# A change to a kernel

A Trainium2 kernel in raw Bass. Each change is traced through the code before it is run; then its result is given, and at the end why.

## The inputs

From the reference program:

~~~python
kernel_name = 'mk_vit_tower_cls_d1_tok_img768_r4_ffe6b0'
~~~

The reference program's inputs, by name, type and shape:

~~~text
x: float32 [8, 3, 128, 128]
cls_tok: float32 [1, 1, 192]
L0_tok_W: float32 [768, 192]
L0_tok_b: float32 [192]
L0_tok_positions: float32 [1, 192, 14, 14]
L0_tok_cls_embedding: float32 [1, 1, 192]
L0_attn_Wqr: float32 [192, 192]
L0_attn_Wqi: float32 [192, 192]
L0_attn_Wkr: float32 [192, 192]
L0_attn_Wki: float32 [192, 192]
L0_attn_Wv: float32 [192, 192]
L0_ffn_attn_q: float32 [4, 192, 768]
L0_ffn_attn_k: float32 [4, 192, 768]
L0_ffn_attn_v: float32 [4, 192, 768]
L0_ffn_attn_o: float32 [4, 768, 192]
L0_ffn_ffn_wi: float32 [4, 192, 768]
L0_ffn_ffn_wo: float32 [4, 768, 192]
L0_ffn_ln1: float32 [4, 192]
L0_ffn_ln2: float32 [4, 192]
L0_ffn_ln_f: float32 [192]
L0_ffn_rel_emb: float32 [32, 12]
L0_ffn_gate_w: float32 [2, 192, 8]
L0_ffn_moe_w1: float32 [2, 8, 192, 768]
L0_ffn_moe_w2: float32 [2, 8, 768, 192]
~~~

## The kernel

This version passes the check below. Parts that the changes do not touch are left out, as marked.

~~~python
from contextlib import ExitStack
import numpy as _np
import concourse.bass as bass
from concourse import mybir
ALU = mybir.AluOpType
ACT = mybir.ActivationFunctionType
AX_X = mybir.AxisListType.X
F32 = mybir.dt.float32
F32R = mybir.dt.float32r
U32 = mybir.dt.uint32
I32 = mybir.dt.int32
B, S = 8, 66
PATCHES = 64
D, TAIL = 192, 64
HALF_B = B // 2
NT = HALF_B * S
H, DK = 12, 64
HC, DC = 12, 16
F = 768
KT = F // 128
LAYERS, EXPERTS = 4, 8
MOE_LAYERS = (1, 3)
PATCH_K = 768 // 128
HG = H // 2
RT, RTN = 3, NT // 3
EPS_LN, EPS_RMS = 1e-5, 1e-6
WC = 3 * 2 * D
SMALL_LOADS = 3 * 3 + 2 * len(MOE_LAYERS) + 1
NVEC = 3 + 2 * LAYERS + 1
def blocks_of(layer):
    return 1 + (EXPERTS if layer in MOE_LAYERS else 0)
def stages():
    def y(hf, layer, blk):
        yield ("y_tail", hf, layer, blk)
        yield ("y_main", hf, layer, blk)
    def o(hf, layer):
        yield ("o_tail", hf, layer)
        yield ("o_main", hf, layer)
        yield ("fold", hf, layer, "o")
    def split_block(layer, blk):
        yield ("split", None, "w1", layer, blk)
        yield ("split", None, "w2", layer, blk)
    yield ("bias", 0)
    for name in ("emb", "mean"):
        for hf in range(2):
            yield (name, hf, "tokens") if name == "mean" else (name, hf)
    yield ("squares", 0, "complex")
    yield ("norm", 0, "complex", 0)
    yield ("squares", 1, "complex")
    yield ("norm", 1, "complex", 0)
    yield ("scale", 0, "complex", 0)
    yield ("scale", 1, "complex", 0)
    for i in range(3):
        yield ("split", None, "qkv", 0, i)
    for part in range(3):
        yield ("cproj", 0, part)
    for b in range(HALF_B):
        yield ("cscores", 0, b)
        if b < 3:
            yield ("cproj", 1, b)
    yield ("croot", 0)
    for b in range(HALF_B):
        yield ("cscores", 1, b)
    yield ("croot", 1)
    yield ("cexp", 0, 0)
    yield ("cexp", 0, 1)
    yield ("cvals", 0)
    yield ("cexp", 0, 2)
    yield ("ctp", 0, 0)
    yield ("cexp", 0, 3)
    yield ("cvals", 1)
    yield ("ctp", 0, 1)
# ... lines 73 to 98 left out
        last = blocks_of(layer) - 1
# ... lines 100 to 226 left out
    def __init__(self):
        self.n = 0
    def next(self):
        self.n += 1
        return self.n
def vit_tower(nc, patches, tok_w, pos, vecs, wcomplex, wvc, sign, onehot, rel_emb,
              attn_q, attn_k, attn_v, attn_o, ffn_wi, ffn_wo, gate_w, moe_w1, moe_w2, out):
    with ExitStack() as ctx:
        def sb(name, shape, dt=F32):
            return ctx.enter_context(nc.sbuf_tensor(name, shape, dt))
        def sem(name):
            return ctx.enter_context(nc.semaphore(name))
        hT = sb("hT", [128, 2, B * S])
# ... lines 240 to 251 left out
        bias = sb("bias", [S, H, S])
# ... lines 253 to 259 left out
        vec = sb("vec", [128, 2, NVEC])
# ... lines 261 to 273 left out
        with nc.sbuf_tensor("cq_late", [128, 3, 3, NT], F32) as cq_late, \
                nc.sbuf_tensor("vc", [S, B, HC // 2, 3, DC], F32) as vc, \
                nc.sbuf_tensor("csq", [S, 2, 2, 3, 2 * S], F32) as csq, \
                nc.sbuf_tensor("probT_late", [S, 2, HG, S], F32) as probT_late:
# ... lines 278 to 282 left out
        CWB_AT = HALF_B * F
        def cwb_of(hf, e):
            at = hf * CWB_AT + e * NT
            return cwb[:, at:at + NT]
        patch_sb = cwb[:, HALF_B * F:B * F].rearrange("p (k n) -> p k n", k=PATCH_K)
        tokw_sb = cwb[:, 0:2 * F].rearrange("p (k n) -> p k n", k=PATCH_K)
        spare = [0, 2 * D, 2 * D + 2 * S, 2 * D + 2 * S + H, 2 * D + 2 * S + H + 2 * PATCHES]
        wvc_sb, oneh_sb, rel_sb, posT = [cwb[:, B * D + i:B * D + j] for i, j in zip(spare, spare[1:])]
        wvc_sb = wvc_sb.rearrange("p (a n) -> p a n", a=2)
        oneh_sb, rel_sb = oneh_sb[0:32], rel_sb[0:32]
        posT = posT.rearrange("p (a n) -> p a n", a=2)
        prob_late = cwb[0:S, B * F - HALF_B * H * S:B * F].rearrange("p (b h n) -> p b h n", b=HALF_B, h=H)
        wcx = [w1[1][:, :, :, :].rearrange("p x a n -> p (x a n)")[:, 0:2 * WC].rearrange("p (a n) -> p a n", a=2),
               w2[1][:, :, :].rearrange("p k n -> p (k n)")[:, 0:2 * WC].rearrange("p (a n) -> p a n", a=2)]
        rawcx = raw[:, :, :].rearrange("p s n -> p (s n)")[:, 0:2 * WC].rearrange("p (a n) -> p a n", a=2)
        qk_flat = qk[:, :, :, :].rearrange("p a k n -> p (a k n)")
        cq = [qk_flat[:, 0:9 * NT].rearrange("p (g m n) -> p g m n", g=3, m=3), cq_late]
        probTs = [probT, probT_late]
        def banks(name, n):
            return [ctx.enter_context(nc.psum_tensor(f"{name}{i}", [128, 512], F32)) for i in range(n)]
        pa = banks("pa", 3)
        pd = banks("pd", 3)
        ps = banks("ps", 2)
        in_tok, in_bias, in_small, in_cx = sem("in_tok"), sem("in_bias"), sem("in_small"), sem("in_cx")
        raw_loaded = [sem("raw_loaded0"), sem("raw_loaded1")]
        cx_hi, cx_split = sem("cx_hi"), sem("cx_split")
        chunk_hi = sem("chunk_hi")
        chunk_split = sem("chunk_split")
        pool_step, dve_step = sem("pool_step"), sem("dve_step")
        consts_ready = sem("consts_ready")
        a_full, a_free = sem("a_full"), sem("a_free")
        d_full, d_free = sem("d_full"), sem("d_free")
        s_full, s_free = sem("s_full"), sem("s_free")
        h1_ready = sem("h1_ready")
        sq_ready, rs_ready, x_ready = sem("sq_ready"), sem("rs_ready"), sem("x_ready")
        csq_free = sem("csq_free")
# ... lines 319 to 327 left out
        FFN = [(layer, blk) for layer in range(LAYERS) for blk in range(blocks_of(layer))]
        def ffn_no(layer, blk):
            return FFN.index((layer, blk))
        def chunk_source(kind, layer, i):
            if kind == "qkv":
                return (attn_q, attn_k, attn_v)[i][layer]
            if kind == "o":
                return attn_o[layer]
            if i == 0:
                return (ffn_wi if kind == "w1" else ffn_wo)[layer]
            return (moe_w1 if kind == "w1" else moe_w2)[MOE_LAYERS.index(layer), i - 1]
        def rows_in(kind):
            return kind in ("qkv", "w1")
        def chunks_until(kind, layer, i):
            return chunks.index((kind, layer, i)) + 1
        A_GROUPS = {"cproj": 3, "cscores": 2, "ctp": 2, "qk": 2 * KT, "v": 2, "pv": 2, "hid": KT, "cwb": EXPERTS}
        D_GROUPS = {"emb": 2, "mean": 1, "norm": 1, "scale": 1, "cvals": HALF_B, "cpv": 1, "pv": 1,
                    "o_tail": 1, "o_main": 1, "fold": 1, "logits": 1, "y_tail": 1, "y_main": 1}
        def groups_after(table, stage):
            return sum(table.get(x[0], 0) for x in order[:order.index(stage) + 1])
        def x_ready_after(stage):
            return sum(x[0] == "scale" and x[2] in ("complex", "ln1", "ln2") for x in order[:order.index(stage) + 1])
        def hid_split_after(y_stage):
            hid = ("hid",) + y_stage[1:]
            return 2 * sum(x[0] == "hid" for x in order[:order.index(hid) + 1])
        def probs(u):
            return prob_late[:, u - HALF_B] if HALF_B <= u < B else prob[:, u % HALF_B]
        def chunk_places(c):
            kind, layer, i = chunks[c]
            slot = raw[:, c % 2, :]
            if rows_in(kind):
                w = wqkv[:, :, i] if kind == "qkv" else w1[ffn_no(layer, i) % 2]
                return slot.rearrange("p (a n) -> p a n", a=2), w[:, 0], w[:, 1]
            w = wo if kind == "o" else w2[ffn_no(layer, i) % 2]
            return slot[:, 0:KT * D].rearrange("p (k n) -> p k n", k=KT), w[:, :, 0:D], w[:, :, D:2 * D]
        block = ctx.enter_context(nc.Block())
        @block.sync
        def _(sp):
            sp.dma_start(oneh_sb, onehot).then_inc(in_bias, 16)
            sp.dma_start(rel_sb, rel_emb).then_inc(in_bias, 16)
            sp.dma_start(tokw_sb[:, :, 0:D], tok_w.rearrange("(k p) n -> p k n", p=128)).then_inc(in_tok, 16)
            sp.dma_start(tokw_sb[:, :, D:256], tok_w.rearrange("(k p) n -> p k n", p=128)[:, :, 128:D]).then_inc(in_tok, 16)
            sp.dma_start(patch_sb, patches.rearrange("(k p) n -> p k n", p=128)).then_inc(in_tok, 16)
            sp.dma_start(rawcx[:, 0, :], wcomplex[0:128]).then_inc(in_cx, 16)
            sp.dma_start(rawcx[0:TAIL, 1, :], wcomplex[128:D]).then_inc(in_cx, 16)
            sp.dma_start(rawcx[TAIL:128, 1, :], wcomplex[128:D]).then_inc(in_cx, 16)
            sp.wait_ge(cx_split, 1)
            for c, (kind, layer, i) in enumerate(chunks):
                if c >= 2:
                    sp.wait_ge(chunk_split, c - 1)
                src = chunk_source(kind, layer, i)
                slot = raw[:, c % 2, :]
                if rows_in(kind):
                    dst = slot.rearrange("p (a n) -> p a n", a=2)
                    sp.dma_start(dst[:, 0, :], src[0:128]).then_inc(raw_loaded[c % 2], 16)
                    sp.dma_start(dst[0:TAIL, 1, :], src[128:D]).then_inc(raw_loaded[c % 2], 16)
                    sp.dma_start(dst[TAIL:128, 1, :], src[128:D]).then_inc(raw_loaded[c % 2], 16)
                else:
                    sp.dma_start(slot[:, 0:KT * D].rearrange("p (k n) -> p k n", k=KT),
                                 src.rearrange("(k p) n -> p k n", p=128)).then_inc(raw_loaded[c % 2], 16)
            for hf in range(2):
                sp.wait_ge(out_ready, hf + 1)
                cols = slice(hf * NT, (hf + 1) * NT)
                sp.dma_start(out[0:128, cols], hT[:, 0, cols]).then_inc(out_done, 16)
                sp.dma_start(out[128:D, cols], hT[0:TAIL, 1, cols]).then_inc(out_done, 16)
            sp.wait_ge(out_done, 64)
        @block.gpsimd
        def _(pool):
            steps, chunk_no, subs, muls = Tally(), Tally(), Tally(), Tally()
            def diagonal(dst, base):
                return nc.gpsimd.affine_select(out=dst[:, :], in_=dst[:, :], compare_op=ALU.not_equal, fill=1.0,
                                               base=base, pattern=[[-1, 128]], channel_multiplier=1)
            def done(ins):
                ins.then_inc(pool_step, 1)
                pool.wait_ge(pool_step, steps.next())
            nc.gpsimd.memset(mean_w[:, :], 1.0 / D)
            done(nc.gpsimd.memset(exponent[:, :], -0.5))
            done(nc.gpsimd.memset(ident[:, :], 0.0))
            done(diagonal(ident, 0))
            done(nc.gpsimd.memset(fold[:, :], 0.0))
            done(diagonal(fold, 0))
            done(diagonal(fold, TAIL))
            diagonal(fold, -TAIL).then_inc(consts_ready, 1)
            for e in range(EXPERTS):
                ins = nc.gpsimd.memset(iota[:, e:e + 1], float(e))
            ins.then_inc(consts_ready, 1)
            def low_parts():
                c = chunk_no.next() - 1
                kind, layer, i = chunks[c]
                pool.wait_ge(chunk_hi, c + 1)
                src, hi, lo = chunk_places(c)
                if not rows_in(kind):
                    done(nc.gpsimd.tensor_tensor(lo[:, :, TAIL:], src[:, :, 0:128], hi[:, :, 0:128].bitcast(F32), ALU.subtract))
                    src, hi, lo = src[:, :, 128:], hi[:, :, 128:], lo[:, :, 0:TAIL]
                nc.gpsimd.tensor_tensor(lo, src, hi.bitcast(F32), ALU.subtract).then_inc(chunk_split, 1)
            def sub_max():
                u = subs.next() - 1
                p, m = probs(u), mx[:, u % B]
                pool.wait_ge(max_ready, u + 1)
                nc.gpsimd.tensor_tensor(p, p, m.unsqueeze(2).to_broadcast([S, H, S]), ALU.subtract).then_inc(sub_ready, 1)
            def scale_probs():
                u = muls.next() - 1
                p, r = probs(u), rc[:, u % B]
                pool.wait_ge(rcp_ready, u + 1)
                nc.gpsimd.tensor_tensor(p, p, r.unsqueeze(2).to_broadcast([S, H, S]), ALU.mult).then_inc(prob_ready, 1)
            def inverse_root(stage):
                pool.wait_ge(d_free, groups_after(D_GROUPS, stage))
                nc.gpsimd.tensor_tensor(rs[:, stage[1], :], var[:, :], exponent[:, :], ALU.pow).then_inc(rs_ready, 1)
            nc.gpsimd.memset(vc[:, :, :, :, :], 0.0).then_inc(consts_ready, 1)
            pool.wait_ge(cx_hi, 1)
            nc.gpsimd.tensor_tensor(wcx[1], rawcx, wcx[0].bitcast(F32), ALU.subtract).then_inc(cx_split, 1)
            for stage in order:
# ... lines 440 to 456 left out
        def _(pe):
            a_no, d_no, s_no, sq_no, rs_no, cacc_no = (Tally() for _ in range(6))
            def next_bank(banks, tally, free):
                g, n = tally.next() - 1, len(banks)
                if g >= n:
                    pe.wait_ge(free, g - n + 1)
                return banks[g % n]
            def bank_a():
                return next_bank(pa, a_no, a_free)
            def bank_d():
                return next_bank(pd, d_no, d_free)
            def bank_s():
                return next_bank(ps, s_no, s_free)
            def mm(out_ap, lhsT, rhs, first, last):
                return nc.tensor.matmul(out_ap, lhsT, rhs, start=first, stop=last)
            def product(out_ap, pairs, full):
                for n, (lhsT, rhs) in enumerate(pairs):
                    last = mm(out_ap, lhsT, rhs, n == 0, n == len(pairs) - 1)
                last.then_inc(full, 1)
            def split_pairs(w_hi, w_lo, x, cols):
                return [(w_hi[:, 0, cols], x[:, 0]), (w_hi[:, 0, cols], x[:, 1]), (w_lo[:, 0, cols], x[:, 0]),
                        (w_hi[:, 1, cols], x[:, 2]), (w_lo[:, 1, cols], x[:, 2])]
            def column_sums(src, full):
                product(bank_d()[:, 0:NT], [(mean_w[:, :], src[:, 0, :]), (mean_w[0:TAIL, :], src[0:TAIL, 1, :])], full)
            def out_pairs(w, x, part):
                pairs = []
                for k in range(KT):
                    if part == "tail":
                        pairs += [(w[:, k, 128:256], x[:, 0, k]), (w[:, k, 128:256], x[:, 1, k])]
                    else:
                        pairs += [(w[:, k, 0:128], x[:, 0, k]), (w[:, k, 0:128], x[:, 1, k]), (w[:, k, 256:384], x[:, 0, k])]
                return pairs
            def half_cols(hf):
                return slice(hf * NT, (hf + 1) * NT)
            def transposes(u, g, bank, full):
                for j in range(HG):
                    last = nc.tensor.transpose(bank[0:S, j * S:(j + 1) * S], probs(u)[:, g * HG + j, :], ident[0:S, 0:S])
                last.then_inc(full, 1)
            def values(u, g, bank, ready):
                pe.wait_ge(a_free, ready)
                for j in range(HG):
                    h = g * HG + j
                    at = DK * (h % 2)
                    last = mm(bank[at:at + DK, (h // 2) * S:(h // 2 + 1) * S], vtok[0:S, u % B, h * DK:(h + 1) * DK],
                              probT[:, g, j, :], True, True)
                if g == 1:
                    last.then_inc(d_full, 1)
            waiting = []
            def context(u):
                pe.wait_ge(prob_ready, u + 1)
                if len(waiting) == 2:
                    values(*waiting.pop(0))
                transposes(u, 0, bank_a(), a_full)
                flush()
                bank = bank_d()
                waiting.append((u, 0, bank, a_no.n))
                transposes(u, 1, bank_a(), a_full)
                waiting.append((u, 1, bank, a_no.n))
            def flush():
                while waiting:
                    values(*waiting.pop(0))
            pe.wait_ge(in_bias, 32)
            for stage in order:
                name, hf = stage[0:2]
                if name in D_GROUPS and name != "pv":
                    flush()
                if name == "bias":
                    for k in range(S):
                        if k in (0, 42):
                            bank = bank_s()
                        at = (k % 42) * H
                        last = mm(bank[0:S, at:at + H], oneh_sb[:, S - 1 - k:2 * S - 1 - k], rel_sb, True, True)
                        if k in (41, S - 1):
                            last.then_inc(s_full, 1)
                elif name == "emb":
                    if hf == 0:
                        pe.wait_ge(in_tok, 48)
                        pe.wait_ge(in_small, 16 * SMALL_LOADS)
                        pe.wait_ge(consts_ready, 2)
                    for a in range(2):
                        cols = slice(hf * HALF_B * PATCHES, (hf + 1) * HALF_B * PATCHES)
                        product(bank_d()[:, 0:HALF_B * PATCHES],
                                [(tokw_sb[:, k, a * 128:(a + 1) * 128], patch_sb[:, k, cols]) for k in range(PATCH_K)], d_full)
                elif name == "mean":
                    pe.wait_ge(d_free, groups_after(D_GROUPS, ("emb", hf) if stage[2] == "tokens" else ("cpv", hf, HALF_B - 1)))
                    column_sums(hT[:, :, half_cols(hf)], d_full)
                elif name == "norm":
                    pe.wait_ge(sq_ready, sq_no.next())
                    bank = bank_d()
                    for r in range(RT):
                        cols = slice(r * RTN, (r + 1) * RTN)
                        mm(bank[0:RTN, r:r + 1], sq[:, 0, cols], mean_w[:, 0:1], True, False)
                        last = mm(bank[0:RTN, r:r + 1], sq[0:TAIL, 1, cols], mean_w[0:TAIL, 0:1], False, True)
                    last.then_inc(d_full, 1)
                elif name == "scale":
                    pe.wait_ge(rs_ready, rs_no.next())
                    bank = bank_d()
                    for r in range(RT):
                        last = mm(bank[:, r * RTN:(r + 1) * RTN], rs[:, hf, r:r + 1].to_broadcast([RTN, 128]),
                                  ident[0:RTN, 0:RTN], True, True)
                    last.then_inc(d_full, 1)
                elif name == "cproj":
                    if stage[2] == 0:
                        pe.wait_ge(x_ready, x_ready_after(("scale", hf, "complex", 0)))
                        if hf == 0:
                            pe.wait_ge(cx_split, 1)
                    for m in range(3 * stage[2], 3 * stage[2] + 3):
                        product(bank_a()[:, 0:NT], split_pairs(wcx[0], wcx[1], xs[hf], slice(m * 128, (m + 1) * 128)), a_full)
                elif name == "cvals":
                    for b in range(HALF_B):
                        cols = slice(b * S, (b + 1) * S)
                        product(bank_d()[0:S, 0:D], [(xn[hf][:, 0, cols], wvc_sb[:, 0, :]),
                                                     (xn[hf][0:TAIL, 1, cols], wvc_sb[0:TAIL, 1, :])], d_full)
                elif name == "cscores":
                    b = stage[2]
                    if b == 0:
                        pe.wait_ge(a_free, groups_after(A_GROUPS, ("cproj", hf, 2)))
                    cols = slice(b * S, (b + 1) * S)
                    for first, bank, full in ((0, bank_s, s_full), (2, bank_a, a_full)):
                        pair = [bank(), bank()]
                        for j in range(3):
                            for g in range(2):
# ... lines 579 to 587 left out
                elif name == "cpv":
                    u = hf * HALF_B + stage[2]
                    pe.wait_ge(a_free, groups_after(A_GROUPS, ("ctp",) + stage[1:]))
                    bank = bank_d()
                    for a in range(2):
                        for odd in range(2):
                            for c in range(4):
                                q = 4 + c % 2 if a else c
                                h = 2 * q + odd
                                last = mm(bank[32 * c:32 * c + 32, a * S:(a + 1) * S], vc[:, u, q, odd:odd + 2, :],
                                          probTs[u % 2][:, h // HG, h % HG, :], odd == 0, odd == 1)
                    last.then_inc(d_full, 1)
                elif name == "qk":
                    layer = stage[2]
                    pe.wait_ge(x_ready, x_ready_after(("scale", hf, "ln1", layer)))
                    flush()
                    for i in range(2):
# ... lines 605 to 682 left out
        def _(act):
            a_no, s_no, pair_no, subs, hid_no, diff_no, chunk_no = (Tally() for _ in range(7))
            loads = [0, 0]
            def bank_a():
                g = a_no.next() - 1
                act.wait_ge(a_full, g + 1)
                return pa[g % len(pa)]
            def copy_a(dst, sign=None):
                src = bank_a()[:, 0:NT]
                if sign is None:
                    nc.scalar.activation(dst, src, ACT.Copy).then_inc(a_free, 1)
                else:
                    nc.scalar.activation(dst, src, ACT.Identity, scale=sign).then_inc(a_free, 1)
            def copy_transposed(g):
                src = bank_a()[0:S, 0:HG * S].rearrange("p (h n) -> p h n", h=HG)
                nc.scalar.activation(probT[:, g], src, ACT.Copy).then_inc(a_free, 1)
            def exps():
                u = subs.next() - 1
                act.wait_ge(sub_ready, u + 1)
                nc.scalar.activation(probs(u), probs(u), ACT.Exp).then_inc(exp_ready, 1)
            def high_part():
                c = chunk_no.next() - 1
                kind, layer, i = chunks[c]
                loads[c % 2] += 48 if rows_in(kind) else 16
                act.wait_ge(raw_loaded[c % 2], loads[c % 2])
                if kind == "qkv" and layer:
                    act.wait_ge(a_full, groups_after(A_GROUPS, ("v", 1, layer - 1, HALF_B - 1)))
                elif kind == "o" and layer:
                    act.wait_ge(d_full, groups_after(D_GROUPS, ("o_main", 1, layer - 1)))
                elif kind in ("w1", "w2") and ffn_no(layer, i) == 1:
                    act.wait_ge(a_full, groups_after(A_GROUPS, ("cproj", 1, 2)))
                elif kind == "w1" and ffn_no(layer, i) >= 2:
                    act.wait_ge(a_full, groups_after(A_GROUPS, ("hid", 1) + FFN[ffn_no(layer, i) - 2]))
                elif kind == "w2" and ffn_no(layer, i) >= 2:
                    act.wait_ge(d_full, groups_after(D_GROUPS, ("y_main", 1) + FFN[ffn_no(layer, i) - 2]))
                src, hi, lo = chunk_places(c)
                nc.scalar.activation(hi, src, ACT.Copy).then_inc(chunk_hi, 1)
            def squares(stage, at):
                hf, kind = stage[1:3]
                source = [x for x in order[:at] if x[0] in ("mean", "scale", "fold") and x[1] == hf][-1]
                before = [x for x in order[:at] if x[0] == "norm"]
                act.wait_ge(d_free, groups_after(D_GROUPS, source))
                if before:
                    act.wait_ge(d_full, groups_after(D_GROUPS, before[-1]))
                src = xn[hf][:, :, :] if kind in ("complex", "encoder") else hT[:, :, hf * NT:(hf + 1) * NT]
                nc.scalar.activation(sq[:, :, :], src, ACT.Square).then_inc(sq_ready, 1)
            for dst, src in ((vec, vecs), (posT, pos), (wvc_sb, wvc)):
                act.dma_start(dst[:, 0, :], src[0:128]).then_inc(in_small, 16)
                act.dma_start(dst[0:TAIL, 1, :], src[128:D]).then_inc(in_small, 16)
                act.dma_start(dst[TAIL:128, 1, :], src[128:D]).then_inc(in_small, 16)
            act.dma_start(sgn[:, :], sign).then_inc(in_small, 16)
            for m in range(len(MOE_LAYERS)):
                act.dma_start(gate[:, m, 0, :], gate_w[m, 0:128]).then_inc(in_small, 16)
                act.dma_start(gate[0:TAIL, m, 1, :], gate_w[m, 128:D]).then_inc(in_small, 16)
            act.wait_ge(in_cx, 48)
            nc.scalar.activation(wcx[0], rawcx, ACT.Copy).then_inc(cx_hi, 1)
            for at, stage in enumerate(order):
                name, hf = stage[0:2]
                if name == "cproj":
                    if hf == 0 and stage[2] == 0:
                        act.wait_ge(in_small, 16 * SMALL_LOADS)
                    for j in range(3):
                        copy_a(cq[hf][:, stage[2], j, :], sgn[:, 0:1] if stage[2] == 2 else None)
                elif name == "squares":
                    squares(stage, at)
                elif name == "mean" and stage[2] == "encoder":
                    act.wait_ge(d_free, groups_after(D_GROUPS, ("cpv", hf, HALF_B - 1)))
                    nc.scalar.activation(h1T[:, :, hf * NT:(hf + 1) * NT], hT[:, :, hf * NT:(hf + 1) * NT], ACT.Copy).then_inc(h1_ready, 1)
                elif name == "cscores":
                    for pair in range(2):
                        n = pair_no.next() - 1
                        if n >= 2:
                            act.wait_ge(csq_free, n - 1)
                        for g in range(2):
                            if pair == 0:
                                k = s_no.next() - 1
                                act.wait_ge(s_full, 2 + k + 1)
                                bank, free = ps[k % 2], s_free
                            else:
# ... lines 762 to 764 left out
                elif name == "croot":
                    for b in range(HALF_B):
                        u = hf * HALF_B + b
                        act.wait_ge(csq_free, 2 * (u + 1))
                        nc.scalar.activation(probs(u), probs(u), ACT.Sqrt, scale=1.0 / DC).then_inc(sqrt_ready, 1)
                elif name == "cexp":
                    exps()
                elif name == "ctp":
                    u = hf * HALF_B + stage[2]
                    for g in range(2):
                        src = bank_a()[0:S, 0:HG * S].rearrange("p (j n) -> p j n", j=HG)
                        nc.scalar.activation(probTs[u % 2][:, g], src, ACT.Copy).then_inc(a_free, 1)
                elif name == "scores_end" or name == "scores" and stage[3]:
                    exps()
                elif name == "v":
                    layer, b = stage[2:4]
                    if b == 0 and layer - 1 in MOE_LAYERS:
                        act.wait_ge(d_free, groups_after(D_GROUPS, ("y_main", hf, layer - 1, EXPERTS)))
                    for n in range(2):
                        nc.scalar.activation(vtok[0:S, hf * HALF_B + b, n * F // 2:(n + 1) * F // 2], bank_a()[0:S, 0:F // 2],
# ... lines 785 to 809 left out
        def _(dve):
            d_no, s_no, steps, maxes, sums = (Tally() for _ in range(5))
            hid_no, eg_no, cacc_no, norms = (Tally() for _ in range(4))
            def done(ins):
                ins.then_inc(dve_step, 1)
                dve.wait_ge(dve_step, steps.next())
            def bank_d():
                g = d_no.next() - 1
                dve.wait_ge(d_full, g + 1)
                return pd[g % len(pd)]
            def bank_s():
                g = s_no.next() - 1
                dve.wait_ge(s_full, g + 1)
                return ps[g % 2]
            def half(t, hf):
                return t[:, :, hf * NT:(hf + 1) * NT]
            def max_of(u):
                nc.vector.tensor_reduce(mx[:, u % B], probs(u), AX_X, ALU.max).then_inc(max_ready, 1)
            def sum_of():
                u = sums.next() - 1
                dve.wait_ge(exp_ready, u + 1)
                done(nc.vector.tensor_reduce(rc[:, u % B], probs(u), AX_X, ALU.add))
                nc.vector.reciprocal(rc[:, u % B], rc[:, u % B]).then_inc(rcp_ready, 1)
            def split_x(hf):
                x, z = xn[hf], xs[hf]
                done(nc.vector.tensor_copy(z[:, 0:3:2, :], x[:, :, :]))
                nc.vector.tensor_tensor(z[:, 1, :], x[:, 0, :], z[:, 0, :].bitcast(F32), ALU.subtract)
                nc.vector.tensor_tensor(z[TAIL:128, 2, :], x[TAIL:128, 1, :], z[TAIL:128, 2, :].bitcast(F32),
                                        ALU.subtract).then_inc(x_ready, 1)
            def norm(hf, kind):
                centered = kind in ("complex", "encoder")
                n = norms.next() - 1
                if n:
                    dve.wait_ge(rs_ready, n)
                nc.vector.tensor_scalar(var[:, :], bank_d()[0:RTN, 0:RT], EPS_LN if centered else EPS_RMS, None,
                                        ALU.add).then_inc(d_free, 1)
            def scale(hf, kind, layer):
# ... lines 847 to 859 left out
                for a in range(2):
                    ins = nc.vector.scalar_tensor_tensor(out=xn[hf][:, a, :], in0=h[:, a, :], scalar=vec[:, a, w_no:w_no + 1],
                                                         in1=bank[:, 0:NT], op0=ALU.mult, op1=ALU.mult)
                ins.then_inc(d_free, 1)
                dve.wait_ge(d_free, d_no.n)
                if kind == "final":
                    nc.vector.tensor_tensor(h, xn[hf][:, :, :], half(h1T, hf), ALU.add).then_inc(out_ready, 1)
                else:
                    split_x(hf)
            def router(hf):
                bank = bank_d()
                nc.vector.tensor_copy(lg[:, :, :], bank[0:RTN, 0:RT * EXPERTS].rearrange("p (r e) -> p r e", r=RT)).then_inc(d_free, 1)
                dve.wait_ge(d_free, d_no.n)
                for r in range(RT):
                    ins = nc.vector.max(top[:, r, :], lg[:, r, :])
# ... lines 875 to 879 left out
                done(nc.vector.tensor_copy(topf[:, :, :], topi[:, :, :]))
                dve.wait_ge(eg_ready, eg_no.next())
                done(nc.vector.tensor_scalar(gsc[:, :, 2:3], gsc[:, :, 1:2], 1.0, None, ALU.add))
                done(nc.vector.reciprocal(gsc[:, :, 3:4], gsc[:, :, 2:3]))
# ... lines 884 to 887 left out
                done(ins)
                nc.vector.tensor_tensor(cw[:, hf, :, :], cw[:, hf, :, :], lg[:, :, :], ALU.add).then_inc(cw_ready, 1)
            def add_part(bank, dst, weight, first, last=False):
                if weight is None:
                    if first:
                        ins = nc.vector.tensor_copy(dst, bank[:, 0:NT])
                    else:
                        ins = nc.vector.tensor_tensor(dst, bank[:, 0:NT], dst, ALU.add)
                    ins.then_inc(d_free, 1)
                    dve.wait_ge(d_free, d_no.n)
                    return
                nc.vector.tensor_tensor(rt[:, :], bank[:, 0:NT], weight, ALU.mult).then_inc(d_free, 1)
                dve.wait_ge(d_free, d_no.n)
                ins = nc.vector.tensor_tensor(dst, dst, rt[:, :], ALU.add)
                if last:
                    ins.then_inc(cacc_ready, 1)
                    dve.wait_ge(cacc_ready, cacc_no.next())
                else:
                    done(ins)
            for stage in order:
                name, hf = stage[0:2]
                if name == "bias":
                    for k0, k1 in ((0, 42), (42, S)):
                        bank = bank_s()
                        nc.vector.tensor_copy(bias[:, :, k0:k1], bank[0:S, 0:(k1 - k0) * H].rearrange("p (k h) -> p h k", h=H)).then_inc(s_free, 1)
                elif name == "emb":
                    if hf == 0:
                        dve.wait_ge(in_small, 16 * SMALL_LOADS)
                        dve.wait_ge(consts_ready, 2)
                    h = half(hT, hf)
                    for a in range(2):
                        bank = bank_d()
                        hb = h[:, a, :].rearrange("p (b s) -> p b s", b=HALF_B)
                        nc.vector.tensor_copy(hb[:, :, 0:2], vec[:, a, 0:2].unsqueeze(1).to_broadcast([128, HALF_B, 2]))
                        nc.vector.scalar_tensor_tensor(out=hb[:, :, 2:S], in0=bank[:, 0:HALF_B * PATCHES].rearrange("p (b s) -> p b s", b=HALF_B),
                                                       scalar=vec[:, a, 2:3], in1=posT[:, a, :].unsqueeze(1).to_broadcast([128, HALF_B, PATCHES]),
                                                       op0=ALU.add, op1=ALU.add).then_inc(d_free, 1)
                elif name == "mean":
                    h = half(hT, hf)
                    dve.wait_ge(d_free, d_no.n)
                    bank = bank_d()
                    for a in range(2):
                        ins = nc.vector.scalar_tensor_tensor(out=xn[hf][:, a, :], in0=bank[:, 0:NT], scalar=-1.0, in1=h[:, a, :],
                                                             op0=ALU.mult, op1=ALU.add)
                    ins.then_inc(d_free, 1)
                    dve.wait_ge(d_free, d_no.n)
                elif name == "norm":
                    norm(hf, stage[2])
                elif name == "scale":
                    scale(hf, *stage[2:])
                elif name == "cvals":
                    if hf == 0:
                        dve.wait_ge(consts_ready, 3)
                    for b in range(HALF_B):
                        bank = bank_d()
                        nc.vector.tensor_copy(vc[:, hf * HALF_B + b, :, 0:3:2, :],
                                              bank[0:S, 0:D].rearrange("p (q x c) -> p q x c", q=HC // 2, x=2)).then_inc(d_free, 1)
                elif name == "cscores":
                    u = hf * HALF_B + stage[2]
                    heads = probs(u).rearrange("p (j g) n -> p g j n", g=4)
                    for pair in range(2):
                        if pair == 0:
                            dve.wait_ge(s_free, 2 + 2 * (u + 1))
                        else:
                            dve.wait_ge(a_free, groups_after(A_GROUPS, stage))
                        c = csq[:, pair]
                        nc.vector.tensor_tensor(heads[:, 2 * pair:2 * pair + 2], c[:, :, :, 0:S], c[:, :, :, S:2 * S],
                                                ALU.add).then_inc(csq_free, 1)
                    s_no.n += 2
                elif name == "croot":
                    for b in range(HALF_B):
                        u = maxes.next() - 1
                        dve.wait_ge(sqrt_ready, u + 1)
                        max_of(u)
                elif name == "cexp":
                    sum_of()
                elif name == "cpv":
                    h = half(hT, hf)[:, :, stage[2] * S:(stage[2] + 1) * S]
                    nc.vector.tensor_tensor(h, bank_d()[:, 0:2 * S].rearrange("p (a n) -> p a n", a=2), h, ALU.add).then_inc(d_free, 1)
                elif name == "scores":
                    b = stage[3]
                    u = maxes.next() - 1
                    if stage[2] or hf:
                        dve.wait_ge(a_full, groups_after(A_GROUPS, ("pv", 1 - hf, stage[2] - (1 - hf), b)))
                    for g in range(2):
                        heads = slice(g, H, 2)
                        nc.vector.tensor_tensor(prob[:, b, heads, :], bank_s()[0:S, 0:HG * S].rearrange("p (h n) -> p h n", h=HG),
                                                bias[:, heads, :], ALU.add).then_inc(s_free, 1)
                    dve.wait_ge(s_free, s_no.n)
                    max_of(u)
                    if b:
# ... lines 979 to 1008 left out
_INS = ["patches", "tok_w", "pos", "vecs", "wcomplex", "wvc", "sign", "onehot", "rel_emb",
        "attn_q", "attn_k", "attn_v", "attn_o", "ffn_wi", "ffn_wo", "gate_w", "moe_w1", "moe_w2"]
def _relative_buckets():
    up = _np.array([n if n < 8 else 8 + sum(n >= edge for edge in (12, 16, 23, 32, 46, 64, 91)) for n in range(S)])
    return {d: (16 if d > 0 else 0) + int(up[abs(d)]) for d in range(1 - S, S)}
def kernel(**inputs):
# ... lines 1015 to 1022 left out
    onehot = _np.zeros((32, 2 * S), _np.float32)
# ... lines 1024 to 1043 left out
    for name in _INS:
        a = _np.ascontiguousarray(arrays[name])
        feed[f"in_{name}_dram"] = a
        args.append(nc.dram_tensor(f"in_{name}_dram", a.shape, mybir.dt.from_np(a.dtype), kind="ExternalInput").ap())
    args.append(nc.dram_tensor("out_dram", (D, B * S), mybir.dt.float32, kind="ExternalOutput").ap())
# ... lines 1049 to 1052 left out
~~~

## The check

Each version is built for the chip and then run in the instruction-level simulator with its race detector on. The run must end, and the outputs must be finite and agree with the reference within bounds. A version can fail by a data race, a semaphore race, a deadlock, NaN or inf, wrong values, a read of memory that it has not written, or a refusal by the build. The simulator fills memory that was never written with NaN and refuses most reads of bytes that still belong to an earlier tile. The race detector takes semaphore waits and drains, with what follows from them, as order. Queue order serves between TensorE's matmuls and transposes, except in the row-tile case below; on another engine it does not order a compute instruction's write after an earlier compute instruction's read, whatever the distance. It also counts as data races, when nothing orders them, two engines on one PSUM bank and 32-partition quadrant, reads included; two matmuls from different row tiles of one tiling mode into one bank and quadrant; and two Pool instructions in which different Q7 cores both read or both write the same 16 partitions, the cores being counted from each operand's start partition. A wait on an engine's compute instruction covers its earlier compute instructions. Most reads of SBUF or PSUM bytes last written under another tensor's name are refused, padding included.

## Change 1, to the kernel above

~~~diff
--- before.py
+++ after.py
@@ -25,7 +25,9 @@
 RT, RTN = 3, NT // 3
 EPS_LN, EPS_RMS = 1e-5, 1e-6
 WC = 3 * 2 * D
-SMALL_LOADS = 3 * 3 + 2 * len(MOE_LAYERS) + 1
+VEC_LOADS = 2 * 3
+SMALL_LOADS = 3 + 2 * len(MOE_LAYERS) + 1
+BIAS_KEYS = ((0, 18), (18, 42), (42, S))
 NVEC = 3 + 2 * LAYERS + 1
 def blocks_of(layer):
     return 1 + (EXPERTS if layer in MOE_LAYERS else 0)
@@ -40,24 +42,31 @@
     def split_block(layer, blk):
         yield ("split", None, "w1", layer, blk)
         yield ("split", None, "w2", layer, blk)
-    yield ("bias", 0)
-    for name in ("emb", "mean"):
-        for hf in range(2):
-            yield (name, hf, "tokens") if name == "mean" else (name, hf)
+    yield ("cls", 0)
+    yield ("bias", 0, 0)
+    yield ("emb", 0, 0)
+    yield ("emb", 0, 1)
+    yield ("emb", 1, 0)
+    yield ("mean", 0, "tokens")
     yield ("squares", 0, "complex")
+    yield ("emb", 1, 1)
     yield ("norm", 0, "complex", 0)
+    yield ("mean", 1, "tokens")
     yield ("squares", 1, "complex")
+    yield ("bias", 0, 1)
+    yield ("scale", 0, "complex", 0)
     yield ("norm", 1, "complex", 0)
-    yield ("scale", 0, "complex", 0)
-    yield ("scale", 1, "complex", 0)
+    yield ("bias", 0, 2)
     for i in range(3):
         yield ("split", None, "qkv", 0, i)
     for part in range(3):
         yield ("cproj", 0, part)
     for b in range(HALF_B):
         yield ("cscores", 0, b)
-        if b < 3:
-            yield ("cproj", 1, b)
+        if b == 0:
+            yield ("scale", 1, "complex", 0)
+        else:
+            yield ("cproj", 1, b - 1)
     yield ("croot", 0)
     for b in range(HALF_B):
         yield ("cscores", 1, b)
@@ -303,7 +312,8 @@
         pa = banks("pa", 3)
         pd = banks("pd", 3)
         ps = banks("ps", 2)
-        in_tok, in_bias, in_small, in_cx = sem("in_tok"), sem("in_bias"), sem("in_small"), sem("in_cx")
+        in_tok, in_bias, in_small, in_cx = [sem("in_tok0"), sem("in_tok1")], sem("in_bias"), sem("in_small"), sem("in_cx")
+        in_vec = sem("in_vec")
         raw_loaded = [sem("raw_loaded0"), sem("raw_loaded1")]
         cx_hi, cx_split = sem("cx_hi"), sem("cx_split")
         chunk_hi = sem("chunk_hi")
@@ -341,7 +351,7 @@
         def chunks_until(kind, layer, i):
             return chunks.index((kind, layer, i)) + 1
         A_GROUPS = {"cproj": 3, "cscores": 2, "ctp": 2, "qk": 2 * KT, "v": 2, "pv": 2, "hid": KT, "cwb": EXPERTS}
-        D_GROUPS = {"emb": 2, "mean": 1, "norm": 1, "scale": 1, "cvals": HALF_B, "cpv": 1, "pv": 1,
+        D_GROUPS = {"emb": 1, "mean": 1, "norm": 1, "scale": 1, "cvals": HALF_B, "cpv": 1, "pv": 1,
                     "o_tail": 1, "o_main": 1, "fold": 1, "logits": 1, "y_tail": 1, "y_main": 1}
         def groups_after(table, stage):
             return sum(table.get(x[0], 0) for x in order[:order.index(stage) + 1])
@@ -363,11 +373,11 @@
         block = ctx.enter_context(nc.Block())
         @block.sync
         def _(sp):
-            sp.dma_start(oneh_sb, onehot).then_inc(in_bias, 16)
-            sp.dma_start(rel_sb, rel_emb).then_inc(in_bias, 16)
-            sp.dma_start(tokw_sb[:, :, 0:D], tok_w.rearrange("(k p) n -> p k n", p=128)).then_inc(in_tok, 16)
-            sp.dma_start(tokw_sb[:, :, D:256], tok_w.rearrange("(k p) n -> p k n", p=128)[:, :, 128:D]).then_inc(in_tok, 16)
-            sp.dma_start(patch_sb, patches.rearrange("(k p) n -> p k n", p=128)).then_inc(in_tok, 16)
+            sp.dma_start(tokw_sb[:, :, 0:D], tok_w.rearrange("(k p) n -> p k n", p=128)).then_inc(in_tok[0], 16)
+            sp.dma_start(tokw_sb[:, :, D:256], tok_w.rearrange("(k p) n -> p k n", p=128)[:, :, 128:D]).then_inc(in_tok[0], 16)
+            for hf in range(2):
+                cols = slice(hf * HALF_B * PATCHES, (hf + 1) * HALF_B * PATCHES)
+                sp.dma_start(patch_sb[:, :, cols], patches.rearrange("(k p) n -> p k n", p=128)[:, :, cols]).then_inc(in_tok[hf], 16)
             sp.dma_start(rawcx[:, 0, :], wcomplex[0:128]).then_inc(in_cx, 16)
             sp.dma_start(rawcx[0:TAIL, 1, :], wcomplex[128:D]).then_inc(in_cx, 16)
             sp.dma_start(rawcx[TAIL:128, 1, :], wcomplex[128:D]).then_inc(in_cx, 16)
@@ -414,6 +424,8 @@
             def low_parts():
                 c = chunk_no.next() - 1
                 kind, layer, i = chunks[c]
+                if c == 0:
+                    pool.wait_ge(x_ready, 1)
                 pool.wait_ge(chunk_hi, c + 1)
                 src, hi, lo = chunk_places(c)
                 if not rows_in(kind):
@@ -515,13 +527,14 @@
             def flush():
                 while waiting:
                     values(*waiting.pop(0))
-            pe.wait_ge(in_bias, 32)
             for stage in order:
                 name, hf = stage[0:2]
                 if name in D_GROUPS and name != "pv":
                     flush()
                 if name == "bias":
-                    for k in range(S):
+                    if stage[2] == 0:
+                        pe.wait_ge(in_bias, 32)
+                    for k in range(*BIAS_KEYS[stage[2]]):
                         if k in (0, 42):
                             bank = bank_s()
                         at = (k % 42) * H
@@ -529,16 +542,16 @@
                         if k in (41, S - 1):
                             last.then_inc(s_full, 1)
                 elif name == "emb":
-                    if hf == 0:
-                        pe.wait_ge(in_tok, 48)
-                        pe.wait_ge(in_small, 16 * SMALL_LOADS)
+                    a = stage[2]
+                    if a == 0:
+                        pe.wait_ge(in_tok[hf], 16 if hf else 48)
+                    if a == 0 and hf == 0:
                         pe.wait_ge(consts_ready, 2)
-                    for a in range(2):
-                        cols = slice(hf * HALF_B * PATCHES, (hf + 1) * HALF_B * PATCHES)
-                        product(bank_d()[:, 0:HALF_B * PATCHES],
-                                [(tokw_sb[:, k, a * 128:(a + 1) * 128], patch_sb[:, k, cols]) for k in range(PATCH_K)], d_full)
+                    cols = slice(hf * HALF_B * PATCHES, (hf + 1) * HALF_B * PATCHES)
+                    product(bank_d()[:, 0:HALF_B * PATCHES],
+                            [(tokw_sb[:, k, a * 128:(a + 1) * 128], patch_sb[:, k, cols]) for k in range(PATCH_K)], d_full)
                 elif name == "mean":
-                    pe.wait_ge(d_free, groups_after(D_GROUPS, ("emb", hf) if stage[2] == "tokens" else ("cpv", hf, HALF_B - 1)))
+                    pe.wait_ge(d_free, groups_after(D_GROUPS, ("emb", hf, 1) if stage[2] == "tokens" else ("cpv", hf, HALF_B - 1)))
                     column_sums(hT[:, :, half_cols(hf)], d_full)
                 elif name == "norm":
                     pe.wait_ge(sq_ready, sq_no.next())
@@ -563,6 +576,8 @@
                     for m in range(3 * stage[2], 3 * stage[2] + 3):
                         product(bank_a()[:, 0:NT], split_pairs(wcx[0], wcx[1], xs[hf], slice(m * 128, (m + 1) * 128)), a_full)
                 elif name == "cvals":
+                    if hf == 0:
+                        pe.wait_ge(in_small, 16 * SMALL_LOADS)
                     for b in range(HALF_B):
                         cols = slice(b * S, (b + 1) * S)
                         product(bank_d()[0:S, 0:D], [(xn[hf][:, 0, cols], wvc_sb[:, 0, :]),
@@ -726,10 +741,12 @@
                     act.wait_ge(d_full, groups_after(D_GROUPS, before[-1]))
                 src = xn[hf][:, :, :] if kind in ("complex", "encoder") else hT[:, :, hf * NT:(hf + 1) * NT]
                 nc.scalar.activation(sq[:, :, :], src, ACT.Square).then_inc(sq_ready, 1)
-            for dst, src in ((vec, vecs), (posT, pos), (wvc_sb, wvc)):
-                act.dma_start(dst[:, 0, :], src[0:128]).then_inc(in_small, 16)
-                act.dma_start(dst[0:TAIL, 1, :], src[128:D]).then_inc(in_small, 16)
-                act.dma_start(dst[TAIL:128, 1, :], src[128:D]).then_inc(in_small, 16)
+            act.dma_start(oneh_sb, onehot).then_inc(in_bias, 16)
+            act.dma_start(rel_sb, rel_emb).then_inc(in_bias, 16)
+            for dst, src, loaded in ((vec, vecs, in_vec), (posT, pos, in_vec), (wvc_sb, wvc, in_small)):
+                act.dma_start(dst[:, 0, :], src[0:128]).then_inc(loaded, 16)
+                act.dma_start(dst[0:TAIL, 1, :], src[128:D]).then_inc(loaded, 16)
+                act.dma_start(dst[TAIL:128, 1, :], src[128:D]).then_inc(loaded, 16)
             act.dma_start(sgn[:, :], sign).then_inc(in_small, 16)
             for m in range(len(MOE_LAYERS)):
                 act.dma_start(gate[:, m, 0, :], gate_w[m, 0:128]).then_inc(in_small, 16)
@@ -906,22 +923,24 @@
                     done(ins)
             for stage in order:
                 name, hf = stage[0:2]
-                if name == "bias":
-                    for k0, k1 in ((0, 42), (42, S)):
+                if name == "cls":
+                    dve.wait_ge(in_vec, 16 * VEC_LOADS)
+                    dve.wait_ge(consts_ready, 2)
+                    for a in range(2):
+                        nc.vector.tensor_copy(hT[:, a, :].rearrange("p (b s) -> p b s", b=B)[:, :, 0:2],
+                                              vec[:, a, 0:2].unsqueeze(1).to_broadcast([128, B, 2]))
+                elif name == "bias":
+                    if stage[2]:
+                        k0, k1 = (0, 42) if stage[2] == 1 else (42, S)
                         bank = bank_s()
                         nc.vector.tensor_copy(bias[:, :, k0:k1], bank[0:S, 0:(k1 - k0) * H].rearrange("p (k h) -> p h k", h=H)).then_inc(s_free, 1)
                 elif name == "emb":
-                    if hf == 0:
-                        dve.wait_ge(in_small, 16 * SMALL_LOADS)
-                        dve.wait_ge(consts_ready, 2)
-                    h = half(hT, hf)
-                    for a in range(2):
-                        bank = bank_d()
-                        hb = h[:, a, :].rearrange("p (b s) -> p b s", b=HALF_B)
-                        nc.vector.tensor_copy(hb[:, :, 0:2], vec[:, a, 0:2].unsqueeze(1).to_broadcast([128, HALF_B, 2]))
-                        nc.vector.scalar_tensor_tensor(out=hb[:, :, 2:S], in0=bank[:, 0:HALF_B * PATCHES].rearrange("p (b s) -> p b s", b=HALF_B),
-                                                       scalar=vec[:, a, 2:3], in1=posT[:, a, :].unsqueeze(1).to_broadcast([128, HALF_B, PATCHES]),
-                                                       op0=ALU.add, op1=ALU.add).then_inc(d_free, 1)
+                    a = stage[2]
+                    bank = bank_d()
+                    hb = half(hT, hf)[:, a, :].rearrange("p (b s) -> p b s", b=HALF_B)
+                    nc.vector.scalar_tensor_tensor(out=hb[:, :, 2:S], in0=bank[:, 0:HALF_B * PATCHES].rearrange("p (b s) -> p b s", b=HALF_B),
+                                                   scalar=vec[:, a, 2:3], in1=posT[:, a, :].unsqueeze(1).to_broadcast([128, HALF_B, PATCHES]),
+                                                   op0=ALU.add, op1=ALU.add).then_inc(d_free, 1)
                 elif name == "mean":
                     h = half(hT, hf)
                     dve.wait_ge(d_free, d_no.n)
~~~

### Trace

1. The diff, hunk by hunk.
- Constants: `VEC_LOADS` = 6; `SMALL_LOADS` goes from 14 to 3 + 4 + 1 = 8; new `BIAS_KEYS` (0,18), (18,42), (42,66).
- `stages()`: new `cls`; `bias` in three parts; `emb` per (hf, a); mean, squares, norm and scale reordered; `scale` 1 and `cproj` 1 moved among `cscores` 0.
- Semaphores: `in_tok` becomes a list of two; `in_vec` is new.
- `D_GROUPS`: `emb` 2 → 1.
- Sync: `onehot` and `rel_emb` loads removed; patches loaded in two column halves.
- Pool: `low_parts` with c = 0 waits `x_ready` 1.
- PE: `in_bias` wait moved; `bias` loops over one key range per stage; `emb` does one half of D per stage; `cvals` waits `in_small`.
- ACT: issues the `oneh`/`rel` loads; vec and pos count on `in_vec`.
- DVE: `cls` writes two token columns for all B; `bias` copies in stages 1 and 2; `emb` does one `a`.

2. Load counts. `in_small` receives wvc 3, sign 1, gate 2·2 = 4, so 8·16 = 128 = `16 * SMALL_LOADS`. `in_vec` receives vec 3 and pos 3, so 96 = `16 * VEC_LOADS`. `in_tok[0]` gets two token-weight loads and patches half 0, 48; `in_tok[1]` gets 16. The waits are 48, 16, 96 and 128, each the full sum, so no partial DMA count can pass for data, which is the hazard the Trainium skill's DMA page describes. These agree.

3. Are moved reads still covered? PE reads `oneh_sb`/`rel_sb` after `pe.wait_ge(in_bias, 32)` in stage ("bias",0,0). DVE reads `vec` and `posT` after the `in_vec` wait in `cls`. PE reads `wvc_sb` after its new `in_small` wait, and ACT reads `sgn` after its own. Patch columns for hf = 1 are 256:512 of 512, loaded under `in_tok[1]`. Any DVE use of `gate` would lie in left-out lines; none is printed. This closes as far as printed.

4. D group numbers in the new order, zero-based: emb00 0, emb01 1, emb10 2, mean0 3, emb11 4, norm0 5, mean1 6, scale0 7, norm1 8, scale1 after that. Banks `pd[g % 3]`: 0, 1, 2, 0, 1, 2, 0, 1, 2. PE and DVE walk the same order. PE mean0 waits `d_free` ≥ 2 (emb01), mean1 waits ≥ 5 (emb11). `squares` 0 waits `d_free` ≥ 4; `squares` 1 waits ≥ 7 and `d_full` ≥ 6, so `sq` is not overwritten before norm0 has read it. DVE norm1 waits `rs_ready` 1 before rewriting `var`. These hold.

5. Could the order deadlock? PE scale0 needs `rs_ready` 1, which needs DVE norm0, which needs PE norm0: all earlier. Pool's `x_ready` 1 comes from DVE scale0; DVE reaches norm1 only after that, so Pool needs nothing later. PE cproj(1,0) comes after scale1, so `x_ready` 2 is reachable. How Pool dispatches its stages lies in left-out lines; nothing printed shows a cycle.

6. The PE `bias` branch now spans three stages. Its lines are `for k in range(*BIAS_KEYS[stage[2]]):` with `if k in (0, 42): bank = bank_s()`. Stage 0: k = 0 takes `ps[0]`, and k = 0..17 write columns 0..215. Stage 1: k = 18..41 never matches 0 or 42, so `bank` is whatever the Python local last held. Does any branch assign it between the two? `emb` passes `bank_d()` straight to `product`; `column_sums` does likewise. But `norm` contains `bank = bank_d()`, in the same function scope, and ("norm",0,"complex",0) stands before ("bias",0,1).

7. Follow it. At norm0 `bank` becomes `pd[2]` (group 5). mean1 leaves it alone, and `squares` 1 is not a PE stage. In stage 1, k = 18 has `at` = 216, so its matmul goes to `pd[2][0:66, 216:228]`; k = 30 goes to 360:372; k = 41 goes to 492:504 and increments `s_full` to 1. All 24 matmuls land in `pd[2]`, not `ps[0]`. Stage 2 starts at k = 42 and takes a fresh bank, `ps[1]`, correctly.

8. Who else uses `pd[2]` then? DVE norm0 reads `bank_d()[0:RTN, 0:RT]`, which is `pd[2][0:88, 0:3]`, after `d_full` ≥ 6, and raises `d_free` to 6. Between norm0 and bias stage 1 PE meets only mean1's waits: `next_bank` with g = 6 waits `d_free` ≥ 4, and the explicit wait is 5. Bias stage 1 has no wait of its own. So nothing orders these writes after DVE's read. The columns differ, but partitions 0..65 share quadrants 0 to 2 of one bank. The Trainium skill's PSUM page says engines must be kept apart by bank × quadrant, and that disjoint columns still collide. This is a bank conflict, a data race under the check.

9. A second consequence. DVE `bias` stage 1 waits `s_full` ≥ 1 and copies `ps[0][0:66, 0:504]`. Columns 216..503 were never written in `ps[0]`, and no earlier stage but ("bias",0,0) uses that bank. That is a read of unwritten PSUM.

10. Which comes first? DVE runs norm0 before bias stage 1, and the latter also waits for the k = 41 matmul. Both sides of the `pd[2]` race therefore take place before the unwritten read, and the missing order does not depend on timing. The forecast is a data race on `pd[2]` between PE's misplaced bias matmuls and DVE's norm0 read. The unwritten columns of `ps[0]` are the runner-up if the race were not reported first.

Verdict before the run: it fails with a data race (chance of passing: 3 in 100).

### Result

The version failed with a data race.

~~~text
PsumBankConflict: PSUM bank conflict (core 0): DVE READ(pd2) and the earlier PE WRITE(pd2) both use PSUM bank 5, partitions 0-31, and nothing orders them: the earlier instruction is PE instruction #59 and engine DVE is only synchronized with PE instructions through #50.
Prior Instruction I-712 :  PE Matmult out=[dt.float32@pd2_set+288:[[512, 66], [1, 12]]] in=[dt.float32@vtok_set+2052:[[6144, 32], [1, 12]], dt.float32@vtok_set+1961:[[6144, 32], [1, 66]]] start_tensor_calc=True stop_tensor_calc=True tile_size=(32, 128) tile_position=(0, 0) 
Current Instruction I-8933 : DVE TensorScalarPtr wait:S[d_full]>=6 out=[dt.float32@var_set:[[3, 88], [1, 3]]] in=[dt.float32@pd2_set:[[512, 88], [1, 3]], 0.00001] op0=AluOpType.add reverse0=False op1=AluOpType.bypass reverse1=False apply_transpose=False is_tensor_scalar_addr=False is_scalar_tensor_tensor=False is_tensor_tensor_scan=False negate_second_output=False  update:S[d_free]++1
~~~

## Trying a fix

Step 6 found this fault. `PE WRITE(pd2)` at `pd2_set+288` is the k = 24 bias matmul (24·12 = 288), sent there by norm0's `bank`; `I-8933`, waiting only `d_full` >= 6, is norm0's read. The bias bank needs a name that no other branch rebinds.

~~~diff
--- before.py
+++ after.py
@@ -537,7 +537,7 @@
                     for k in range(*BIAS_KEYS[stage[2]]):
                         if k in (0, 42):
-                            bank = bank_s()
+                            bias_bank = bank_s()
                         at = (k % 42) * H
-                        last = mm(bank[0:S, at:at + H], oneh_sb[:, S - 1 - k:2 * S - 1 - k], rel_sb, True, True)
+                        last = mm(bias_bank[0:S, at:at + H], oneh_sb[:, S - 1 - k:2 * S - 1 - k], rel_sb, True, True)
                         if k in (41, S - 1):
                             last.then_inc(s_full, 1)
~~~

Keys 0 to 41 now fill `ps[0]` columns 0 to 503, and `s_full` 1 follows the last of them, so both the `pd2` conflict and the unwritten columns go. No allocation, wait or count changes: keys 42 to 65 still take `ps[1]`, and `s_full` still reaches 2. The remaining risk is a second fault in the reordered start or in left-out lines, which the early stop may have hidden. Printed waits and group numbers agree, so passing is likely. Chance of passing: 88 in 100.

The patched version passed the check.

The pass confirms that rebinding `bank` was the whole of what the check caught: with `bias_bank` the reordered start, its counts and its waits hold in the simulator, while the patched version was not run on a chip. The patch cures the fault, adds no wait and gives up no part of the change. Another place would do: give norm's bank another name, since norm is the only branch that rebinds `bank` between the first two bias stages, though a later branch could then rebind it again.

## Why change 1 failed

The deciding rule stands in the check and in the Trainium skill's page on PSUM: two engines on one bank and 32-partition quadrant need an order between them, even on different columns. In the starting kernel one uninterrupted loop filled k = 0..65, so no other branch rebound `bank` midway.

The kernel would go wrong on a chip too. By the PSUM page an overlap raises `PSUM_COLLISION`; and by the code, whatever the timing, columns 216..503 of `ps[0]` never receive the bias that DVE copies (not run).

The trace in hindsight. Steps 6 to 8 decided it, and they hold: the stale `bank`, group 5 in `pd[2]`, and mean1's waits of 4 and 5 against the 6 that norm0 raises. Step 9's second fault, the unwritten `ps[0]` columns, follows from the code, but the run stopped earlier; the patched version lacks it, since k = 18..41 again write `ps[0]`. Left-out lines limited step 3 (`gate`) and step 5 (Pool's stage dispatch); the pass of the patched version, which keeps those changes, settles both for the simulator.

To carry over. When one loop is split into stages of a dispatcher, check each Python local it carried from trip to trip: list which other branches assign that name between the parts, and which bank it then names.
